# A change to a kernel

A Trainium2 kernel in raw Bass. Each change is traced through the code before it is run; then its result is given, and at the end why.

## The inputs

From the reference program:

~~~python
kernel_name = 'mk_seq_postln_d1_jaxref_r4_5a2d15'
_drawn_inputs = setup_inputs
def setup_inputs(seed: int=0):
    np.random.seed(seed)
    _w = jnp.asarray
    def _L0_attn_setup():
        import jax, jax.numpy as jnp
        import numpy as np
        DIM = 256
        HEADS = 16
        HEAD_DIM = DIM // HEADS
        B, N = (2, 512)
        SCALE = 1.0 / np.float32(np.sqrt(DIM))
        def _split_heads(t):
            b, n, _ = t.shape
            return jnp.moveaxis(t.reshape(b, n, HEADS, HEAD_DIM), 2, 0)
        key = jax.random.key(seed)
        ks = jax.random.split(key, 9)
        s = 0.02
        return {'x': jax.random.normal(ks[0], (B, N, DIM), dtype=jnp.float32), 'Wq': jax.random.normal(ks[1], (DIM, DIM), dtype=jnp.float32) * s, 'bq': jax.random.normal(ks[2], (DIM,), dtype=jnp.float32) * s, 'Wk': jax.random.normal(ks[3], (DIM, DIM), dtype=jnp.float32) * s, 'bk': jax.random.normal(ks[4], (DIM,), dtype=jnp.float32) * s, 'Wv': jax.random.normal(ks[5], (DIM, DIM), dtype=jnp.float32) * s, 'bv': jax.random.normal(ks[6], (DIM,), dtype=jnp.float32) * s, 'Wo': jax.random.normal(ks[7], (DIM, DIM), dtype=jnp.float32) * s, 'bo': jax.random.normal(ks[8], (DIM,), dtype=jnp.float32) * s}
    _L0_attn_in = _L0_attn_setup()
    def _L0_ffn_setup():
        import jax, jax.numpy as jnp
        import numpy as np
        DIM = 256
        HIDDEN = 768
        SCALE = 1.0 / 127.0
        def _dequant(w_int, dtype):
            return w_int.astype(dtype) * jnp.asarray(SCALE, dtype)
        key = jax.random.key(seed)
        k_x, k_g, k_u, k_d = jax.random.split(key, 4)
        x = jax.random.normal(k_x, (4, 512, DIM), dtype=jnp.float32)
        w_gate = jax.random.randint(k_g, (HIDDEN, DIM), -127, 128, dtype=jnp.int32)
        w_up = jax.random.randint(k_u, (HIDDEN, DIM), -127, 128, dtype=jnp.int32)
        w_down = jax.random.randint(k_d, (DIM, HIDDEN), -127, 128, dtype=jnp.int32)
        return {'x': x, 'w_gate': w_gate, 'w_up': w_up, 'w_down': w_down}
    _L0_ffn_in = _L0_ffn_setup()
    _d = {'L0_attn_x': _L0_attn_in['x'], 'L0_attn_Wq': _L0_attn_in['Wq'], 'L0_attn_bq': _L0_attn_in['bq'], 'L0_attn_Wk': _L0_attn_in['Wk'], 'L0_attn_bk': _L0_attn_in['bk'], 'L0_attn_Wv': _L0_attn_in['Wv'], 'L0_attn_bv': _L0_attn_in['bv'], 'L0_attn_Wo': _L0_attn_in['Wo'], 'L0_attn_bo': _L0_attn_in['bo'], 'L0_ffn_w_gate': _L0_ffn_in['w_gate'], 'L0_ffn_w_up': _L0_ffn_in['w_up'], 'L0_ffn_w_down': _L0_ffn_in['w_down']}
    _x0 = _d['L0_attn_x']
    _d['L0_attn_x'] = jax.random.normal(jax.random.fold_in(jax.random.key(seed), 1), (16, 1024, 256), dtype=_x0.dtype)
    del _x0
    return _d
def setup_inputs(seed=0):
    import zlib
    import numpy as np
    out = dict(_drawn_inputs(seed))
    spreads = {}
    factors = {'L0_attn_Wq': 8.0,
     'L0_attn_bq': 8.0,
     'L0_attn_Wk': 8.0,
     'L0_attn_bk': 8.0,
     'L0_attn_Wv': 8.0,
     'L0_attn_bv': 6.011,
     'L0_attn_Wo': 5.493}
    for name, (base, spread) in spreads.items():
        noise = np.random.default_rng([zlib.crc32(name.encode()), seed]).standard_normal(out[name].shape)
        drawn = base * np.exp(spread * noise) if base else spread * noise
        out[name] = jnp.asarray(drawn.astype(out[name].dtype))
    for name, factor in factors.items():
        out[name] = (out[name] * factor).astype(out[name].dtype)
    return out
~~~

## The kernel

This version passes the check below. Parts that the changes do not touch are left out, as marked.

~~~python
from contextlib import ExitStack
import concourse.bass as bass
from concourse import mybir
F32 = mybir.dt.float32
F16 = mybir.dt.float16
BF16 = mybir.dt.bfloat16
I32 = mybir.dt.int32
ALU = mybir.AluOpType
ACT = mybir.ActivationFunctionType
AX_X = mybir.AxisListType.X
RMAX = bass.bass_isa.ReduceOp.max
P = 128
BATCHES = 16
TOKENS = 1024
DIM = 256
HIDDEN = 768
HEADS = 16
HEAD_DIM = DIM // HEADS
TILES = TOKENS // P
CHUNKS = DIM // P
HCHUNKS = HIDDEN // P
HALF = 512
HALVES = TOKENS // HALF
TPH = TILES // HALVES
GROUP = 4
GROUPS = HEADS // GROUP
# ... lines 27 to 39 left out
ROWS = len(Q_PARTS) * HEAD_DIM
SHIFT_ROWS = 3
# ... lines 42 to 53 stand in the diff
POST = len(POST_FILLS)
AT = {what: f for f, what in enumerate(POST_FILLS)}
# ... lines 56 to 58 left out
def build(nc, x, Wq, bq, Wk, bk, Wv, bv, Wo, bo, w_gate, w_up, w_down, out):
    ctx = ExitStack()
    with ctx:
        def sb(name, shape, dt=F32):
            return ctx.enter_context(nc.sbuf_tensor(name, shape, dt))
        def sem(name):
            return ctx.enter_context(nc.semaphore(name))
# ... lines 66 to 70 left out
        x_res = sb("x_res", [P, TILES, DIM])
        xT = sb("xT", [P, CHUNKS, TOKENS])
        parts = sb("parts", [P, 2, 3, TOKENS], BF16)
        rest = sb("rest", [P, 2, HALF])
        squares = sb("squares", [P, 4, TOKENS], BF16)
        inv = sb("inv", [P, HALVES, HALF])
        inv_swapped = sb("inv_swapped", [P, HALVES, HALF])
        outT = sb("outT", [P, GROUPS, TOKENS])
        h32 = sb("h32", [P, 2, HALF])
        WqT = sb("WqT", [P, CHUNKS, DIM])
        WkT = sb("WkT", [P, CHUNKS, DIM])
        WvT = sb("WvT", [P, CHUNKS, DIM])
        WoT = sb("WoT", [P, GROUPS, DIM])
        gateT = sb("gateT", [P, 3, CHUNKS * HIDDEN], BF16)
# ... lines 85 to 91 stand in the diff
        norms = sb("norms", [P, QK])
        norm2 = sb("norm2", [P, 2])
# ... lines 94 to 127 left out
        down_raw = flat[:, 5120:6656].rearrange("p (c n) -> p c n", c=CHUNKS)
        wo_plain = flat[:, 6656:7168]
        w_rest = [flat[:, 7168:7680], flat[:, 7680:8192]]
        psum = ctx.enter_context(nc.psum_tensor("psum", [P, 8, HALF], F32))
        bank = [psum[:, i, :] for i in range(8)]
# ... lines 133 to 138 stand in the diff
        consts_ready = sem("consts_ready")
        pool_step, dve_step = sem("pool_step"), sem("dve_step")
        setup_fill, setup_free = sem("setup_fill"), sem("setup_free")
        x_pre_loaded, x_res_loaded, x_res_biased = sem("x_pre_loaded"), sem("x_res_loaded"), sem("x_res_biased")
        work_fill, work_free = sem("work_fill"), sem("work_free")
        hi_ready, mid_ready, lo_ready, squares_ready = sem("hi_ready"), sem("mid_ready"), sem("lo_ready"), sem("squares_ready")
        parts_stored = [sem("parts_stored0"), sem("parts_stored1")]
        stack_loaded = [sem("stack_loaded0"), sem("stack_loaded1")]
        norm2_ready, norm2_reduced, flag_ready = sem("norm2_ready"), sem("norm2_reduced"), sem("flag_ready")
        gen_fill, gen_free = sem("gen_fill"), sem("gen_free")
        shift_ready, shift_loaded = sem("shift_ready"), sem("shift_loaded")
        scores_ready, probs_ready, pv_done = sem("scores_ready"), sem("probs_ready"), sem("pv_done")
        inv_ready, swapped_ready, acc_free = sem("inv_ready"), sem("swapped_ready"), sem("acc_free")
        post_fill, post_free = sem("post_fill"), sem("post_free")
        x1_hi_ready, tanh_ready, h_hi_ready, h_lo_ready = sem("x1_hi_ready"), sem("tanh_ready"), sem("h_hi_ready"), sem("h_lo_ready")
        stats_ready, rstd_ready, x1_ready, y_ready = sem("stats_ready"), sem("rstd_ready"), sem("x1_ready"), sem("y_ready")
        out_stored = sem("out_stored")
# ... lines 156 to 159 left out
        def _(sp):
            for n, w in enumerate((Wq, Wk, Wv, Wo)):
                sp.dma_start(w4_raw[:, n, :, :], w.rearrange("(c p) k -> p c k", p=P)).then_inc(weights_loaded, 16)
# ... lines 163 to 172 stand in the diff
            for head in range(HEADS):
                c, r = head // CHEADS, (head % CHEADS) * HEAD_DIM
                g, to = head // GROUP, (head % GROUP) * VW + (head % 2) * HEAD_DIM
                sp.dma_start(WoT[to:to + HEAD_DIM, g, :], wo_plain[r:r + HEAD_DIM, c * DIM:(c + 1) * DIM]
                             ).then_inc(wo_placed, 16)
            def store_parts(b, idx):
                sp.wait_ge(lo_ready, QK * b + 2 * idx + 2)
                sp.wait_ge(squares_ready, QK * b + 2 * idx + 2)
                sp.dma_start(parts_dram[b, idx].rearrange("j p n -> p j n"), parts[:, idx % 2, :, :]
                             ).then_inc(parts_stored[idx % 2], 16)
            def load_stack(b, g):
                slot, c, at = g % 2, g // 2, (g % 2) * GROUP
# ... lines 185 to 190 left out
            def load_shift(b, g):
                sp.wait_ge(shift_ready, GROUPS * b + g + 1)
                for r in range(SHIFT_ROWS):
                    sp.dma_start(kstack[ROWS + r:ROWS + r + 1, g % 2, :, :].rearrange("o h (t n) -> o (h t) n", t=TILES),
                                 shift_parts[:, r, :]).then_inc(shift_loaded, 16)
            for idx in range(4):
                store_parts(0, idx)
            for s in range(2):
                sp.wait_ge(parts_stored[s], 32)
            load_stack(0, 0)
            load_shift(0, 0)
# ... lines 202 to 211 stand in the diff
                sp.dma_start(x_res[:, :, :], x_v[b]).then_inc(x_res_loaded, 16)
                load_shift(b, 1)
                if not last:
                    store_parts(b + 1, 0)
                sp.wait_ge(scores_ready, UNITS * b + GROUP * TILES)
                load_stack(b, 2)
                if not last:
# ... lines 219 to 222 left out
                sp.wait_ge(scores_ready, UNITS * b + 2 * GROUP * TILES)
# ... lines 224 to 227 left out
                if not last:
                    sp.wait_ge(scores_ready, UNITS * b + 3 * GROUP * TILES)
                    for s in range(2):
                        sp.wait_ge(parts_stored[s], 32 * (b + 2))
                    load_stack(b + 1, 0)
                    load_shift(b + 1, 0)
                    sp.wait_ge(scores_ready, UNITS * (b + 1))
                    load_stack(b + 1, 1)
                for s in range(2):
                    sp.wait_ge(y_ready, 4 * b + 2 * (s + 1))
# ... lines 238 to 243 left out
            sp.wait_ge(out_stored, 32 * BATCHES)
        @block.gpsimd
        def _(pool):
            step = 0
            def then(ins):
                nonlocal step
                step += 1
                ins.then_inc(pool_step, 1)
                pool.wait_ge(pool_step, step)
            then(nc.gpsimd.memset(ident[:, :], 0.0))
            nc.gpsimd.affine_select(out=ident[:, :], in_=ident[:, :], compare_op=ALU.not_equal, fill=1.0, base=0,
                                    pattern=[[-1, P]], channel_multiplier=1).then_inc(consts_ready, 1)
# ... lines 256 to 259 left out
            nc.gpsimd.affine_select(out=blk, in_=blk, compare_op=ALU.is_ge, fill=0.0, base=HEAD_DIM - 1,
                                    pattern=[[HEAD_DIM, CHEADS], [0, HEAD_DIM]], channel_multiplier=-1
                                    ).then_inc(consts_ready, 1)
            nc.gpsimd.memset(v[:, :, :, HEAD_DIM:2 * HEAD_DIM], 1.0).then_inc(consts_ready, 1)
            nc.gpsimd.memset(WoT[:, :, :], 0.0).then_inc(wo_zeroed, 1)
            then(nc.gpsimd.memset(minus_half[:, :], -0.5))
            then(nc.gpsimd.memset(eps[:, :], EPS))
            then(nc.gpsimd.memset(margin[:, :], NORM_MARGIN))
# ... lines 268 to 282 stand in the diff
                nc.gpsimd.tensor_tensor(norm2_safe[:, :], norm2[:, :], margin[:, :], ALU.mult)
                pool.drain()
                nc.gpsimd.partition_all_reduce(norm2_all[:, :], norm2_safe[:, :], P, RMAX).then_inc(norm2_reduced, 1)
            def make_rstd(b, j, which):
                tiles = slice(2 * j, 2 * j + 2)
                n = TILES * b + 4 * which + j
                pool.wait_ge(stats_ready, n + 1)
                nc.gpsimd.tensor_tensor(vareps[:, tiles], meanvar[:, tiles, 1], eps[:, tiles], ALU.add
                                        ).then_inc(pool_step, 1)
                pool.wait_ge(pool_step, n + 1 + setup_steps)
                nc.gpsimd.tensor_tensor(rstd[:, tiles], vareps[:, tiles], minus_half[:, tiles], ALU.pow
                                        ).then_inc(rstd_ready, 1)
            def batch(b, last):
                pool.wait_ge(x_res_loaded, 16 * (b + 1))
                nc.gpsimd.tensor_tensor(x_res[:, :, :], x_res[:, :, :],
# ... lines 298 to 304 stand in the diff
                    hf, hc = g // HCHUNKS, g % HCHUNKS
                    pool.wait_ge(h_hi_ready, 2 * HCHUNKS * b + g + 1)
                    nc.gpsimd.tensor_tensor(hT[hf][1][:, hc, :], h32[:, g % 2, :], hT[hf][0][:, hc, :], ALU.subtract
# ... lines 308 to 315 stand in the diff
            batch(BATCHES - 1, True)
# ... lines 317 to 334 stand in the diff
                for u in range(UNITS):
                    k, h = u // GROUP, u % GROUP
                    act.wait_ge(scores_ready, UNITS * b + u + 1)
                    if h == 0 and k >= 2:
                        act.wait_ge(pv_done, 2 * STEPS * b + 2 * (k - 1))
                    nc.scalar.activation(probs[:, k % 2, h, :], scores[u % 2].rearrange("p a n -> p (a n)"), ACT.Exp,
# ... lines 341 to 350 stand in the diff
                    act.wait_ge(post_fill, POST * b + f + 1)
                    nc.scalar.activation(x1T[0][:, c, hf * HALF:(hf + 1) * HALF], bank[f % 4], ACT.Copy
                                         ).then_inc(x1_hi_ready, 1)
                def tanh(g):
                    f = AT["gate", g]
                    act.wait_ge(post_fill, POST * b + f + 1)
# ... lines 357 to 366 left out
                for g in range(2 * HCHUNKS):
# ... lines 368 to 370 left out
                    if g == 1:
                        for n in range(2, 4):
# ... lines 373 to 380 stand in the diff
            batch(0, True, False)
            with act.Fori(1, BATCHES - 1) as b:
# ... lines 383 to 385 left out
        def _(dve):
            steps = 0
            def then(ins):
                nonlocal steps
                steps += 1
                ins.then_inc(dve_step, 1)
                dve.wait_ge(dve_step, steps)
            nc.vector.memset(qstack[ROWS:ROWS + SHIFT_ROWS, :, :, :], 1.0).then_inc(consts_ready, 1)
            then(nc.vector.memset(rowmax[:, :], 0.0))
            for f, t in enumerate((wo_plain, WqT, WkT, WvT)):
                dve.wait_ge(setup_fill, f + 1)
                o = t if f == 0 else t[:, :, :].rearrange("p c n -> p (c n)")
                nc.vector.tensor_copy(o, bank[f % 4]).then_inc(setup_free, 1)
# ... lines 399 to 403 left out
            for t in (gateT, upT, downT):
                for i in range(3):
# ... lines 406 to 408 left out
                    ins = nc.vector.tensor_tensor(w_rest[0], bank[f % 4], t[:, 0, cols], ALU.subtract)
                    ins.then_inc(setup_free, 1)
# ... lines 411 to 416 left out
            then(nc.vector.tensor_scalar(wtmp[:, 0:1], wmax[:, 0:1], wmax[:, 1:2], None, ALU.mult))
            then(nc.vector.reciprocal(wtmp[:, 1:2], wtmp[:, 0:1]))
            then(nc.vector.tensor_scalar(h_scale[:, :], wtmp[:, 1:2], H_SCALE, None, ALU.mult))
            then(nc.vector.tensor_scalar(down_scale[:, :], wtmp[:, 0:1], 0.5 * W_SCALE ** 3 / H_SCALE, None, ALU.mult))
# ... lines 421 to 434 stand in the diff
                        dve.wait_ge(lo_ready, QK * b + j - 1)
# ... lines 436 to 459 stand in the diff
                                        ALU.is_ge).then_inc(flag_ready, 1)
            general = dve.alloc_register("dve_general")
            def prepare_shift(n, first=False):
                with dve.If_eq(general, 1):
                    dve.sem_inc(gen_free, 2)
                    with dve.Fori(0, GROUP) as h:
                        for w in range(TILES * HALVES):
                            dve.wait_ge(gen_fill, GEN_FILL * n + TILES * HALVES * h + w + 1)
                            nc.vector.tensor_reduce(halfmax[:, bass.ds(TILES * HALVES * h + w, 1)], bank[RING + w % 2],
                                                    AX_X, ALU.max).then_inc(gen_free, 1)
                    dve.drain()
                    nc.vector.tensor_reduce(rowmax[:, 0:GROUP * TILES],
                                            halfmax[:, :].rearrange("p (n f) -> p n f", f=HALVES), AX_X, ALU.max
                                            ).then_inc(gen_free, 1)
                    R = GROUP * TILES
                    dve.wait_ge(gen_fill, GEN_FILL * (n + 1))
                    nc.vector.tensor_scalar(shift[0:R, 0, :], bank[RING][0:R, 0:P], -1.0, None, ALU.mult)
                    dve.drain()
                    if not first:
                        dve.wait_ge(shift_loaded, 16 * SHIFT_ROWS * n)
                    nc.vector.tensor_copy(shift_parts[:, 0, :], shift[0:R, 0, :])
                    dve.drain()
                    nc.vector.tensor_tensor(shift[0:R, 1, :], shift[0:R, 0, :], shift_parts[:, 0, :], ALU.subtract)
                    dve.drain()
                    nc.vector.tensor_copy(shift_parts[:, 1, :], shift[0:R, 1, :])
                    dve.drain()
                    nc.vector.tensor_tensor(shift_parts[:, 2, :], shift[0:R, 1, :], shift_parts[:, 1, :],
                                            ALU.subtract).then_inc(shift_ready, 1)
                with dve.Else():
                    dve.sem_inc(gen_free, GEN_FREE)
                    if not first:
                        dve.wait_ge(shift_loaded, 16 * SHIFT_ROWS * n)
                    nc.vector.memset(shift_parts[:, :, :], 0.0).then_inc(shift_ready, 1)
            swap = [(i + HEAD_DIM) % VW for i in range(VW)]
            def take_group(b, g):
                for hf in range(HALVES):
                    n = 2 * GROUPS * b + 2 * g + hf + 1
                    dve.wait_ge(pv_done, 2 * STEPS * b + 2 * (TILES * (g + 1) - 1) + hf + 1)
                    nc.vector.reciprocal(inv[:, hf, :], bank[ACC + hf]).then_inc(inv_ready, 1)
                    dve.drain()
                    nc.vector.stream_shuffle(inv_swapped[:, hf, :], inv[:, hf, :], swap).then_inc(swapped_ready, 1)
                    dve.wait_ge(swapped_ready, n)
                    nc.vector.tensor_tensor(outT[:, g, hf * HALF:(hf + 1) * HALF], bank[ACC + hf],
                                            inv_swapped[:, hf, :], ALU.mult).then_inc(acc_free, 1)
            def add_and_stats(b, what, j, scale):
                f = AT[what, j]
                tiles = x_res[:, 2 * j:2 * j + 2, :].rearrange("p t d -> p (t d)")
                dve.wait_ge(post_fill, POST * b + f + 1)
                nc.vector.scalar_tensor_tensor(out=tiles, in0=bank[f % 4], scalar=scale, in1=tiles, op0=ALU.mult,
                                               op1=ALU.add).then_inc(post_free, 1)
# ... lines 510 to 512 left out
                dve.drain()
                for i in range(2):
                    ins = nc.vector.bn_aggr(meanvar[:, 2 * j + i, :], stats[:, 2 * j + i, :])
                ins.then_inc(stats_ready, 1)
            def normalise(b, j, which, done):
                dve.wait_ge(rstd_ready, TILES * b + 4 * which + j + 1)
                for i in range(2):
                    t = 2 * j + i
                    ins = nc.vector.tensor_scalar(x_res[:, t, :], x_res[:, t, :], meanvar[:, t, 0:1],
                                                  rstd[:, t:t + 1], ALU.subtract, ALU.mult)
                ins.then_inc(done, 1)
            def post(b):
# ... lines 525 to 530 left out
                def gate(g):
                    f = AT["gate", g]
                    dve.wait_ge(tanh_ready, 2 * HCHUNKS * b + g + 1)
                    nc.vector.scalar_tensor_tensor(out=gated[g % 2], in0=tanh_out[g % 2], scalar=1.0, in1=bank[f % 4],
                                                   op0=ALU.add, op1=ALU.mult).then_inc(post_free, 1)
                    dve.wait_ge(post_fill, POST * b + f + 2)
                    dve.wait_ge(post_free, POST * b + f + 1)
                    if g >= 2:
                        dve.wait_ge(h_lo_ready, 2 * HCHUNKS * b + g - 1)
# ... lines 540 to 546 stand in the diff
                        normalise(b, j - 1, 0, x1_ready)
                normalise(b, 3, 0, x1_ready)
# ... lines 549 to 555 left out
                for j in range(4):
                    add_and_stats(b, "down", j, down_scale[:, 0:1])
                    if j >= 1:
# ... lines 559 to 564 stand in the diff
                        dve.wait_ge(flag_ready, b + 2)
                    if k % TILES == 0 and k:
                        take_group(b, k // TILES - 1)
                    if k == RELOAD and not last:
# ... lines 569 to 585 stand in the diff
            prepare_shift(0, True)
            batch(0, True, False)
            with dve.Fori(1, BATCHES - 1) as b:
                batch(b, False, False)
# ... lines 590 to 596 stand in the diff
            pe.wait_ge(consts_ready, 4)
            pe.wait_ge(weights_loaded, 16 * 4)
            tiles = []
            for n in (3, 0, 1, 2):
                tiles += [w4_raw[:, n, o, k * P:(k + 1) * P] for k in range(CHUNKS) for o in range(CHUNKS)]
            for raw in (gate_raw, up_raw):
                tiles += [raw[:, hc, k * P:(k + 1) * P] for k in range(CHUNKS) for hc in range(HCHUNKS)]
            tiles += [down_raw[:, c, hc * P:(hc + 1) * P] for hc in range(HCHUNKS) for c in range(CHUNKS)]
            fills = len(tiles) // 4
            for f in range(fills):
                if f == 4:
                    pe.wait_ge(wmax_ready, 1)
                if f >= 4:
                    pe.wait_ge(setup_free, f - 3)
# ... lines 611 to 647 stand in the diff
                slot = g % 2
                kflat = kstack[0:ROWS, slot, :, :].rearrange("r h n -> r (h n)")
                qflat = qstack[0:ROWS, slot, :, :].rearrange("r h n -> r (h n)")
                with pe.If_eq(general, 1):
                    with pe.Fori(0, GROUP) as h:
                        for w in range(TILES * HALVES):
                            t, hf = w // HALVES, w % HALVES
                            if w == 0:
                                stack_here(n, slot, b, g)
                                pe.wait_ge(work_free, work_done)
                            pe.wait_ge(gen_free, GEN_FREE * n + TILES * HALVES * h + w + 1)
                            mm(bank[RING + w % 2], kflat[:, bass.ds(TOKENS * h + P * t, P)],
                               qflat[:, bass.ds(TOKENS * h + HALF * hf, HALF)], True, True).then_inc(gen_fill, 1)
                    pe.wait_ge(gen_free, GEN_FREE * (n + 1))
                    flip(bank[RING][:, 0:P], rowmax[:, :]).then_inc(gen_fill, 1)
                    pe.wait_ge(shift_ready, n + 1)
# ... lines 664 to 672 stand in the diff
                    if t == 0 and h == 0:
                        stack_here(GROUPS * b + g, g % 2, b, g)
                        pe.wait_ge(shift_loaded, 16 * SHIFT_ROWS * (GROUPS * b + g + 1))
                    if u >= 2:
                        pe.wait_ge(probs_ready, UNITS * b + u - 1)
                    for hf in range(HALVES):
                        ins = mm(scores[u % 2][:, hf, :], qstack[:, g % 2, h, t * P:(t + 1) * P],
                                 kstack[:, g % 2, h, hf * HALF:(hf + 1) * HALF], True, True)
                    ins.then_inc(scores_ready, 1)
                def products(k, hf):
                    g, t = k // TILES, k % TILES
                    if hf == 0:
                        pe.wait_ge(probs_ready, UNITS * b + GROUP * (k + 1))
                    if t == 0 and (g >= 1 or not first):
                        pe.wait_ge(acc_free, 2 * GROUPS * b + 2 * (g - 1) + hf + 1)
                    for h in range(GROUP):
                        at = (h % 2) * HEAD_DIM
# ... lines 690 to 696 stand in the diff
                    if k:
                        products(k - 1, 0)
# ... lines 699 to 702 left out
                    if k == RELOAD and not last:
                        pe.reg_load(general, flag[0:1, 0:1])
# ... lines 705 to 726 stand in the diff
                        return POST * b + f + 1
                    for what, n in POST_FILLS[AT["gate", 0]:]:
                        f = AT[what, n]
                        o = bank[f % 4]
                        pe.wait_ge(post_free, POST * b + f - 3)
                        if what == "x1T":
                            ins = flip_x1(f, n)
                        elif what in ("gate", "up"):
# ... lines 735 to 739 left out
                            for m, (k, i, part) in enumerate(terms):
                                at = k * HIDDEN + hc * P
                                ins = mm(o, w[:, part, at:at + P], x1T[i][:, k, hf * HALF:(hf + 1) * HALF],
                                         m == 0, m == len(terms) - 1)
                        else:
                            hf = n // 2
                            pe.wait_ge(h_lo_ready, 2 * HCHUNKS * b + HCHUNKS * (hf + 1))
                            for s in range(2):
# ... lines 748 to 750 left out
                                for m, (hc, i, part) in enumerate(terms):
                                    ins = mm(o[:, s * DIM:(s + 1) * DIM], hT[hf][i][:, hc, t * P:(t + 1) * P],
                                             downT[:, part, hc * DIM:(hc + 1) * DIM], m == 0, m == len(terms) - 1)
                        ins.then_inc(post_fill, 1)
                def flip_x1(f, n):
                    hf, c = n // 2, n % 2
                    pe.wait_ge(x1_ready, 4 * b + 2 * hf + 2)
# ... lines 758 to 773 stand in the diff
                    flip_x1(f, n).then_inc(post_fill, 1)
                with pe.If_eq(wide_weights, 1):
# ... lines 776 to 788 stand in the diff
                attention(b, first, last)
                post(b, last)
# ... lines 791 to 811 left out
~~~

## The check

Each version is built for the chip and then run in the instruction-level simulator with its race detector on. The run must end, and the outputs must be finite and agree with the reference within bounds. A version can fail by a data race, a semaphore race, a deadlock, NaN or inf, wrong values, a read of memory that it has not written, or a refusal by the build. The simulator fills memory that was never written with NaN and refuses most reads of bytes that still belong to an earlier tile. The race detector takes semaphore waits and drains, with what follows from them, as order. Queue order serves between TensorE's matmuls and transposes, except in the row-tile case below; on another engine it does not order a compute instruction's write after an earlier compute instruction's read, whatever the distance. It also counts as data races, when nothing orders them, two engines on one PSUM bank and 32-partition quadrant, reads included; two matmuls from different row tiles of one tiling mode into one bank and quadrant; and two Pool instructions in which different Q7 cores both read or both write the same 16 partitions, the cores being counted from each operand's start partition. A wait on an engine's compute instruction covers its earlier compute instructions. Most reads of SBUF or PSUM bytes last written under another tensor's name are refused, padding included.

## Change 1, to the kernel above

~~~diff
--- before.py
+++ after.py
@@ -42,12 +42,21 @@
 UNITS = HEADS * TILES
 STEPS = GROUPS * TILES
 PREPARE = 4
-T0, QK0, N0, V0, WORK = 0, 4, 12, 20, 24
-QK = N0 - QK0
-STEP_OF = {**{T0 + i: 2 + i for i in range(4)}, **{QK0 + i: 6 + i for i in range(8)},
-           **{N0 + i: 15 + i for i in range(8)}}
+QK = 8
+NEXT_ITEMS = ([(-1, "xT", 0), (-1, "xT", 1), (0, "xT", 2), (0, "xT", 3)] + [(2 + j, "qk", j) for j in range(QK)]
+              + [(16 + j // 2, "norm", j) for j in range(QK)] + [(STEPS, "v", j) for j in range(4)])
+OUT_ITEMS = [(TILES * (g + 1) + 3 + j, "out", 4 * g + j) for g in range(GROUPS - 1) for j in range(4)]
+FIRST = [item[1:] for item in NEXT_ITEMS]
+ITEMS = sorted(NEXT_ITEMS + OUT_ITEMS, key=lambda item: item[0])
+LAST_ITEMS = OUT_ITEMS
 DECIDE = 24
 RELOAD = 28
+def base(b):
+    return len(FIRST) + len(ITEMS) * b
+def place(items, kind, n):
+    return [item[-2:] for item in items].index((kind, n))
+def before(items, step):
+    return sum(item[0] < step for item in items)
 POST_FILLS = ([("out", j) for j in range(4)] + [("x1T", 0), ("x1T", 1)]
               + [(w, g) for g in range(2) for w in ("gate", "up")] + [("x1T", 2), ("x1T", 3)]
               + [(w, g) for g in range(2, 2 * HCHUNKS) for w in ("gate", "up")] + [("down", j) for j in range(4)])
@@ -85,7 +94,7 @@
         upT = sb("upT", [P, 3, CHUNKS * HIDDEN], BF16)
         downT = sb("downT", [P, 3, HCHUNKS * DIM], BF16)
         bqk = sb("bqk", [P, 4])
-        bv_all = sb("bv_all", [P, DIM])
+        bv_col = sb("bv_col", [P, CHUNKS])
         bo_all = sb("bo_all", [P, DIM])
         ident = sb("ident", [P, P])
         blocks = sb("blocks", [P, P], BF16)
@@ -133,6 +142,7 @@
         scores = [psum[:, 2 * s:2 * s + 2, :] for s in range(2)]
         ACC, RING = 4, 6
         parts_dram = nc.dram_tensor("parts_dram", (BATCHES, 4, 3, P, TOKENS), BF16, kind="Internal").ap()
+        bv_spread, wo_bv_made, bo_ready = sem("bv_spread"), sem("wo_bv_made"), sem("bo_ready")
         weights_loaded, ints_loaded, biases_loaded = sem("weights_loaded"), sem("ints_loaded"), sem("biases_loaded")
         wmax_ready, wmax_reduced, wide_ready = sem("wmax_ready"), sem("wmax_reduced"), sem("wide_ready")
         wo_zeroed, wo_placed = sem("wo_zeroed"), sem("wo_placed")
@@ -163,10 +173,10 @@
             for dst, w in ((gate_raw, w_gate), (up_raw, w_up), (down_raw, w_down)):
                 sp.dma_start(dst.bitcast(I32), w.rearrange("(c p) k -> p c k", p=P)).then_inc(ints_loaded, 16)
             sp.dma_start(x_pre[:, :, :], x_v[0]).then_inc(x_pre_loaded, 16)
-            with nc.allow_non_contiguous_dma(reason="two bias vectors, once"):
+            with nc.allow_non_contiguous_dma(reason="three bias vectors, once"):
                 sp.dma_start(bqk[:, 0:2], bq.rearrange("(c p) -> p c", p=P)).then_inc(biases_loaded, 16)
+                sp.dma_start(bv_col[:, :], bv.rearrange("(c p) -> p c", p=P)).then_inc(biases_loaded, 16)
                 sp.dma_start(bqk[:, 2:4], bk.rearrange("(c p) -> p c", p=P)).then_inc(biases_loaded, 16)
-            sp.dma_start(bv_all[:, :], bv.partition_broadcast(P)).then_inc(biases_loaded, 16)
             sp.dma_start(bo_all[:, :], bo.partition_broadcast(P)).then_inc(biases_loaded, 16)
             sp.wait_ge(setup_free, 4)
             sp.wait_ge(wo_zeroed, 1)
@@ -202,10 +212,10 @@
             load_stack(0, 1)
             def batch(b, first, last):
                 if not last:
-                    if not first:
-                        sp.wait_ge(work_fill, WORK * b + QK0)
+                    if first:
+                        sp.wait_ge(work_fill, place(FIRST, "xT", 3) + 1)
                     else:
-                        sp.wait_ge(work_fill, QK0)
+                        sp.wait_ge(work_fill, base(b - 1) + place(ITEMS, "xT", 3) + 1)
                     sp.dma_start(x_pre[:, :, :], x_v[b + 1]).then_inc(x_pre_loaded, 16)
                 if not first:
                     sp.wait_ge(out_stored, 32 * b)
@@ -268,15 +278,13 @@
             pool.wait_ge(wmax_ready, 1)
             nc.gpsimd.partition_all_reduce(wmax_all[:, :], wmax[:, :], P, RMAX).then_inc(wmax_reduced, 1)
             setup_steps = step
-            def split(b, first):
+            def split(b):
                 for j in range(QK):
                     s, idx, hf = j % 2, j // 2, j % 2
                     cols = slice(hf * HALF, (hf + 1) * HALF)
                     pool.wait_ge(mid_ready, QK * b + j + 1)
                     nc.gpsimd.tensor_tensor(parts[:, idx % 2, 2, cols], rest[:, s, :], parts[:, idx % 2, 1, cols],
                                             ALU.subtract).then_inc(lo_ready, 1)
-                    if j == 0 and not first:
-                        pool.wait_ge(work_free, WORK * (b - 1) + V0)
                     nc.gpsimd.tensor_tensor(squares[:, idx, cols], parts[:, idx % 2, 0, cols],
                                             parts[:, idx % 2, 0, cols], ALU.mult).then_inc(squares_ready, 1)
                 pool.wait_ge(norm2_ready, b + 1)
@@ -298,7 +306,7 @@
                                         bo_all[:, :].unsqueeze(1).to_broadcast([P, TILES, DIM]), ALU.add
                                         ).then_inc(x_res_biased, 1)
                 if not last:
-                    split(b + 1, False)
+                    split(b + 1)
                 for j in range(4):
                     make_rstd(b, j, 0)
                 for g in range(2 * HCHUNKS):
@@ -308,8 +316,8 @@
                                             ).then_inc(h_lo_ready, 1)
                 for j in range(4):
                     make_rstd(b, j, 1)
-            pool.wait_ge(biases_loaded, 64)
-            split(0, True)
+            split(0)
+            pool.wait_ge(bo_ready, 1)
             batch(0, False)
             with pool.Fori(1, BATCHES - 1) as b:
                 batch(b, False)
@@ -317,18 +325,27 @@
         @block.scalar
         def _(act):
             act.wait_ge(biases_loaded, 64)
-            def hi(b, j, first):
-                idx, hf, f = j // 2, j % 2, QK0 + j
-                act.wait_ge(work_fill, WORK * b + f + 1)
+            def hi(b, j, start, at, first):
+                idx, hf = j // 2, j % 2
+                act.wait_ge(work_fill, start + at + 1)
                 if hf == 0 and not (first and idx < 2):
                     act.wait_ge(parts_stored[idx % 2], 32 * b + 16 * (idx // 2))
-                nc.scalar.activation(parts[:, idx % 2, 0, hf * HALF:(hf + 1) * HALF], bank[RING + f % 2],
+                nc.scalar.activation(parts[:, idx % 2, 0, hf * HALF:(hf + 1) * HALF], bank[RING + at % 2],
                                      ACT.Identity, bias=bqk[:, idx:idx + 1]).then_inc(hi_ready, 1)
-            def mid(b, j):
+            def mid(j, n):
                 idx, hf = j // 2, j % 2
-                act.wait_ge(work_free, WORK * b + QK0 + j + 1)
+                act.wait_ge(work_free, n + 1)
                 nc.scalar.activation(parts[:, idx % 2, 1, hf * HALF:(hf + 1) * HALF], rest[:, j % 2, :],
                                      ACT.Copy).then_inc(mid_ready, 1)
+            def copy_v(j, start, at):
+                act.wait_ge(work_fill, start + at + 1)
+                for i in range(2):
+                    vt = v[:, 2 * j + i, :, :].rearrange("p r (e d) -> p r e d", e=3)
+                    ins = nc.scalar.activation(
+                        vt[:, :, 0:3:2, :],
+                        bank[RING + at % 2][:, i * DIM:(i + 1) * DIM].rearrange("p (r e d) -> p r e d", e=2, d=HEAD_DIM),
+                        ACT.Copy)
+                ins.then_inc(work_free, 1)
             def attention(b, first, last):
                 if not first:
                     act.wait_ge(post_free, POST * b)
@@ -341,10 +358,16 @@
                                          scale=SCORE_SCALE).then_inc(probs_ready, 1)
                     if last:
                         continue
-                    if h == 1 and k - 1 - STEP_OF[QK0] in range(QK):
-                        hi(b + 1, k - 1 - STEP_OF[QK0], False)
-                    if h == 3 and k - 1 - STEP_OF[QK0] in range(QK):
-                        mid(b + 1, k - 1 - STEP_OF[QK0])
+                    for n, (s, kind, j) in enumerate(ITEMS):
+                        if kind == "qk" and s == k - 1:
+                            if h == 1:
+                                hi(b + 1, j, base(b), n, False)
+                            if h == 3:
+                                mid(j, base(b) + n)
+                if not last:
+                    act.wait_ge(pv_done, 2 * STEPS * (b + 1))
+                    for j in range(4):
+                        copy_v(j, base(b), place(ITEMS, "v", j))
             def post(b):
                 def x1_hi(n):
                     f, hf, c = AT["x1T", n], n // 2, n % 2
@@ -373,8 +396,10 @@
                             x1_hi(n)
                 h_hi(2 * HCHUNKS - 1)
             for j in range(QK):
-                hi(0, j, True)
-                mid(0, j)
+                hi(0, j, 0, place(FIRST, "qk", j), True)
+                mid(j, place(FIRST, "qk", j))
+            for j in range(4):
+                copy_v(j, 0, place(FIRST, "v", j))
             def batch(b, first, last):
                 attention(b, first, last)
                 post(b)
@@ -421,14 +446,20 @@
             then(nc.vector.tensor_reduce(wtmp[:, 2:3], wmax[:, :], AX_X, ALU.max))
             nc.vector.tensor_scalar(wide[:, :], wtmp[:, 2:3], W_EXACT, None, ALU.is_gt).then_inc(wide_ready, 1)
             dve.wait_ge(biases_loaded, 64)
-            def take_work(b, f, first):
-                o = bank[RING + f % 2]
-                if f < QK0:
-                    hf, c = (f - T0) // 2, (f - T0) % 2
-                    dve.wait_ge(work_fill, WORK * b + f + 1)
+            dve.wait_ge(consts_ready, 4)
+            for c in range(CHUNKS):
+                ins = nc.vector.tensor_scalar(rest[:, 0, c * P:(c + 1) * P], ident[:, :], 0.0, bv_col[:, c:c + 1],
+                                              ALU.mult, ALU.add)
+            ins.then_inc(bv_spread, 1)
+            dve.wait_ge(wo_bv_made, 1)
+            nc.vector.tensor_tensor(bo_all[:, :], bank[ACC][:, 0:DIM], bo_all[:, :], ALU.add).then_inc(bo_ready, 1)
+            def take_work(b, kind, j, n, bank_of, first):
+                o = bank[RING + bank_of]
+                if kind == "xT":
+                    hf, c = j // 2, j % 2
+                    dve.wait_ge(work_fill, n + 1)
                     nc.vector.tensor_copy(xT[:, c, hf * HALF:(hf + 1) * HALF], o).then_inc(work_free, 1)
-                elif f < N0:
-                    j = f - QK0
+                elif kind == "qk":
                     idx, hf = j // 2, j % 2
                     dve.wait_ge(hi_ready, QK * b + j + 1)
                     if j >= 2 or not first:
@@ -436,24 +467,20 @@
                     nc.vector.scalar_tensor_tensor(out=rest[:, j % 2, :], in0=o, scalar=bqk[:, idx:idx + 1],
                                                    in1=parts[:, idx % 2, 0, hf * HALF:(hf + 1) * HALF],
                                                    op0=ALU.add, op1=ALU.subtract).then_inc(work_free, 1)
-                elif f < V0:
-                    dve.wait_ge(work_fill, WORK * b + f + 1)
-                    nc.vector.tensor_reduce(norms[:, f - N0:f - N0 + 1], o, AX_X, ALU.max).then_inc(work_free, 1)
-                    if f == V0 - 1:
-                        dve.wait_ge(work_free, WORK * b + V0)
+                elif kind == "norm":
+                    dve.wait_ge(work_fill, n + 1)
+                    nc.vector.tensor_reduce(norms[:, j:j + 1], o, AX_X, ALU.max).then_inc(work_free, 1)
+                    if j == QK - 1:
+                        dve.wait_ge(work_free, n + 1)
                         nc.vector.tensor_reduce(norm2[:, :], norms[:, :].rearrange("p (t j) -> p t j", t=2), AX_X,
                                                 ALU.max).then_inc(norm2_ready, 1)
-                else:
-                    if first and f == V0:
-                        dve.wait_ge(consts_ready, 4)
-                    dve.wait_ge(work_fill, WORK * b + f + 1)
-                    for i in range(2):
-                        vt = v[:, 2 * (f - V0) + i, :, :].rearrange("p r (e d) -> p r e d", e=3)
-                        ins = nc.vector.tensor_tensor(
-                            vt[:, :, 0:3:2, :],
-                            o[:, i * DIM:(i + 1) * DIM].rearrange("p (r e d) -> p r e d", e=2, d=HEAD_DIM),
-                            bv_all[:, :].rearrange("p (r e d) -> p r e d", e=2, d=HEAD_DIM), ALU.add)
-                    ins.then_inc(work_free, 1)
+                elif kind == "out":
+                    if j == 0:
+                        dve.wait_ge(x_res_biased, b + 1)
+                    dve.wait_ge(work_fill, n + 1)
+                    i = 2 * (j % 4)
+                    tiles = x_res[:, i:i + 2, :].rearrange("p t d -> p (t d)")
+                    nc.vector.tensor_tensor(tiles, o, tiles, ALU.add).then_inc(work_free, 1)
             def decide(b):
                 dve.wait_ge(norm2_reduced, b + 1)
                 nc.vector.tensor_scalar(flag[:, :], norm2_all[:, 0:1], norm2_all[:, 1:2], NORM_LIMIT, ALU.mult,
@@ -540,7 +567,6 @@
                     nc.vector.scalar_tensor_tensor(out=h32[:, g % 2, :], in0=gated[g % 2], scalar=h_scale[:, 0:1],
                                                    in1=bank[(f + 1) % 4], op0=ALU.mult, op1=ALU.mult
                                                    ).then_inc(post_free, 1)
-                dve.wait_ge(x_res_biased, b + 1)
                 for j in range(4):
                     add_and_stats(b, "out", j, 1.0)
                     if j >= 1:
@@ -559,6 +585,12 @@
                         normalise(b, j - 1, 1, y_ready)
                 normalise(b, 3, 1, y_ready)
             def batch(b, first, last):
+                items = LAST_ITEMS if last else ITEMS
+                def take_items(step):
+                    for n, (s, kind, j) in enumerate(items):
+                        if s == step:
+                            take_work(b if kind == "out" else b + 1, kind, j, base(b) + n, n % 2, False)
+                take_items(-1)
                 for k in range(STEPS):
                     if k == DECIDE and not last:
                         decide(b + 1)
@@ -569,17 +601,11 @@
                         dve.reg_load(general, flag[0:1, 0:1])
                     if k % TILES == PREPARE and not (last and k // TILES == GROUPS - 1):
                         prepare_shift(GROUPS * b + k // TILES + 1)
-                    if not last:
-                        for f in range(V0):
-                            if STEP_OF[f] == k:
-                                take_work(b + 1, f, False)
+                    take_items(k)
                 take_group(b, GROUPS - 1)
-                if not last:
-                    for f in range(V0, WORK):
-                        take_work(b + 1, f, False)
                 post(b)
-            for f in range(WORK):
-                take_work(0, f, True)
+            for n, (kind, j) in enumerate(FIRST):
+                take_work(0, kind, j, n, n % 2, True)
             decide(0)
             dve.wait_ge(flag_ready, 1)
             dve.reg_load(general, flag[0:1, 0:1])
@@ -590,7 +616,7 @@
             batch(BATCHES - 1, False, True)
         @block.tensor
         def _(pe):
-            def mm(o, lhsT, rhs, start, stop, skip=False):
+            def mm(o, lhsT, rhs, start, stop):
                 return nc.tensor.matmul(o, lhsT, rhs, start=start, stop=stop)
             def flip(o, src):
                 return nc.tensor.transpose(o, src, ident[:, :])
@@ -611,37 +637,50 @@
                 for i in range(4):
                     ins = flip(bank[f % 4][:, i * P:(i + 1) * P], tiles[4 * f + i])
                 ins.then_inc(setup_fill, 1)
+            pe.wait_ge(bv_spread, 1)
+            for c in range(CHUNKS):
+                ins = mm(bank[ACC][:, 0:DIM], rest[:, 0, c * P:(c + 1) * P], wo_plain[:, c * DIM:(c + 1) * DIM],
+                         c == 0, c == CHUNKS - 1)
+            ins.then_inc(wo_bv_made, 1)
             general = pe.alloc_register("pe_general")
             wide_weights = pe.alloc_register("pe_wide")
-            def do_work(b, f, first):
-                o = bank[RING + f % 2]
-                if f >= 2 or not first:
-                    pe.wait_ge(work_free, WORK * b + f - 1)
-                if f < QK0:
-                    hf, c = (f - T0) // 2, (f - T0) % 2
-                    if f == T0:
+            def do_work(b, kind, j, n, bank_of, xT_done, first=False):
+                o = bank[RING + bank_of]
+                if not first:
+                    pe.wait_ge(work_free, n - 1)
+                if kind == "xT":
+                    hf, c = j // 2, j % 2
+                    if j == 0:
                         pe.wait_ge(x_pre_loaded, 16 * (b + 1))
                     for i in range(TPH):
                         ins = flip(o[:, i * P:(i + 1) * P], x_pre[:, hf * TPH + i, c * P:(c + 1) * P])
-                elif f < N0:
-                    idx, hf = (f - QK0) // 2, (f - QK0) % 2
+                elif kind == "qk":
+                    idx, hf = j // 2, j % 2
                     w, c = (WqT, WkT)[idx // 2], idx % 2
-                    if f == QK0:
-                        pe.wait_ge(work_free, WORK * b + QK0)
+                    if j == 0:
+                        pe.wait_ge(work_free, xT_done)
                     for k in range(CHUNKS):
                         ins = mm(o, w[:, k, c * P:(c + 1) * P], xT[:, k, hf * HALF:(hf + 1) * HALF],
                                  k == 0, k == CHUNKS - 1)
-                elif f < V0:
-                    j = f - N0
+                elif kind == "norm":
                     pe.wait_ge(squares_ready, QK * b + j + 1)
                     ins = mm(o, blocks[:, :], squares[:, j // 2, (j % 2) * HALF:(j % 2 + 1) * HALF], True, True)
-                else:
+                elif kind == "v":
                     for i in range(2):
-                        t = 2 * (f - V0) + i
+                        t = 2 * j + i
                         for k in range(CHUNKS):
                             ins = mm(o[:, i * DIM:(i + 1) * DIM], xT[:, k, t * P:(t + 1) * P], WvT[:, k, :],
                                      k == 0, k == CHUNKS - 1)
+                elif kind == "out":
+                    ins = project(b, j // 4, j % 4, o)
                 ins.then_inc(work_fill, 1)
+            def project(b, g, j, o):
+                if j % 2 == 0:
+                    pe.wait_ge(acc_free, 2 * GROUPS * b + 2 * g + j // 2 + 1)
+                for i in range(2):
+                    t = 2 * j + i
+                    ins = mm(o[:, i * DIM:(i + 1) * DIM], outT[:, g, t * P:(t + 1) * P], WoT[:, g, :], True, True)
+                return ins
             def stack_here(n, slot, b, g):
                 pe.wait_ge(stack_loaded[slot], 16 * LOADS * (2 * b + g // 2 + 1))
             def prepare_shift(n, b, g, work_done):
@@ -664,9 +703,15 @@
                 with pe.Else():
                     pe.sem_inc(gen_fill, GEN_FILL)
             def attention(b, first, last):
+                items = LAST_ITEMS if last else ITEMS
+                def do_items(step):
+                    for n, (s, kind, j) in enumerate(items):
+                        if s == step:
+                            do_work(b if kind == "out" else b + 1, kind, j, base(b) + n, n % 2,
+                                    base(b) + place(ITEMS, "xT", 3) + 1)
+                do_items(-1)
                 if not first:
                     pe.wait_ge(post_free, POST * b)
-                pe.wait_ge(work_free, WORK * (b + 1))
                 def score(u):
                     k, h = u // GROUP, u % GROUP
                     g, t = k // TILES, k % TILES
@@ -690,7 +735,6 @@
                         ins = mm(bank[ACC + hf][VW * h:VW * (h + 1), :], v[:, t, (g * GROUP + h) // 2, at:at + VW],
                                  probs[:, k % 2, h, hf * HALF:(hf + 1) * HALF], t == 0, t == TILES - 1)
                     ins.then_inc(pv_done, 1)
-                done = 0
                 for k in range(STEPS):
                     score(GROUP * k)
                     score(GROUP * k + 1)
@@ -705,22 +749,24 @@
                     g = k // TILES
                     if k % TILES == PREPARE and not (last and g == GROUPS - 1):
                         nb = b if g < GROUPS - 1 else b + 1
-                        prepare_shift(GROUPS * b + g + 1, nb, (g + 1) % GROUPS, WORK * (b + 1) + done)
-                    if not last:
-                        for f in range(V0):
-                            if STEP_OF[f] == k:
-                                do_work(b + 1, f, False)
-                                done = f + 1
-                        if k == RELOAD - 1:
-                            pe.wait_ge(flag_ready, b + 2)
-                if not last:
-                    do_work(b + 1, V0, False)
-                    do_work(b + 1, V0 + 1, False)
+                        prepare_shift(GROUPS * b + g + 1, nb, (g + 1) % GROUPS, base(b) + before(items, k))
+                    do_items(k)
+                    if k == RELOAD - 1 and not last:
+                        pe.wait_ge(flag_ready, b + 2)
                 products(STEPS - 1, 0)
                 products(STEPS - 1, 1)
-                if not last:
-                    do_work(b + 1, V0 + 2, False)
-                    do_work(b + 1, V0 + 3, False)
+                def tail(j):
+                    if not last:
+                        n = place(items, "v", j)
+                        do_work(b + 1, "v", j, base(b) + n, n % 2, None)
+                tail(0)
+                tail(1)
+                pe.wait_ge(probs_ready, UNITS * (b + 1))
+                for j in range(4):
+                    project(b, GROUPS - 1, j, bank[j]).then_inc(post_fill, 1)
+                    if j == 1:
+                        tail(2)
+                        tail(3)
             def post(b, last):
                 def feed_forward(w_parts):
                     def ready(f):
@@ -758,16 +804,6 @@
                     for i in range(TPH):
                         ins = flip(bank[f % 4][:, i * P:(i + 1) * P], x_res[:, hf * TPH + i, c * P:(c + 1) * P])
                     return ins
-                pe.wait_ge(probs_ready, UNITS * (b + 1))
-                for j in range(4):
-                    if j % 2 == 0:
-                        pe.wait_ge(acc_free, 2 * GROUPS * b + 2 * (GROUPS - 1) + j // 2 + 1)
-                    for i in range(2):
-                        t = 2 * j + i
-                        for g in range(GROUPS):
-                            ins = mm(bank[j][:, i * DIM:(i + 1) * DIM], outT[:, g, t * P:(t + 1) * P], WoT[:, g, :],
-                                     g == 0, g == GROUPS - 1)
-                    ins.then_inc(post_fill, 1)
                 for n in range(2):
                     f = AT["x1T", n]
                     pe.wait_ge(post_free, POST * b + f - 3)
@@ -776,13 +812,13 @@
                     feed_forward(3)
                 with pe.Else():
                     feed_forward(1)
-            for f in range(WORK):
-                do_work(0, f, True)
+            for n, (kind, j) in enumerate(FIRST):
+                do_work(0, kind, j, n, n % 2, place(FIRST, "xT", 3) + 1, first=n < 2)
             pe.wait_ge(wide_ready, 1)
             pe.wait_ge(flag_ready, 1)
             pe.reg_load(wide_weights, wide[0:1, 0:1])
             pe.reg_load(general, flag[0:1, 0:1])
-            prepare_shift(0, 0, 0, WORK)
+            prepare_shift(0, 0, 0, base(0))
             pe.wait_ge(setup_free, fills)
             pe.wait_ge(wo_placed, 16 * HEADS)
             def batch(b, first, last):
~~~

### Trace

1. Hunks in order.
 - Constants: `T0..WORK` and `STEP_OF` become the lists `FIRST`, `ITEMS`, `LAST_ITEMS`, with `base`, `place` and `before`.
 - `bv_all` becomes `bv_col`, and semaphores `bv_spread`, `wo_bv_made`, `bo_ready` are added.
 - SP: `bv_col` is loaded, and the `x_pre` reload has a new `work_fill` target.
 - Pool: `split` loses its `work_free` wait; `bo_ready` replaces `biases_loaded`.
 - ACT: `hi` and `mid` are re-indexed; new `copy_v` reads banks 6/7, writes `v` and increments `work_free`.
 - DVE: spreads bv into `rest`, updates `bo_all`, and `take_work` gains "out" and loses V.
 - PE: the bv product goes to bank 4; `do_work` is re-indexed; `project` is per group; `tail` places V work around the last projection.

2. Lists. `FIRST` has 4 xT (0..3), 8 qk (4..11), 8 norm (12..19), 4 v (20..23), so 24 items. `ITEMS` adds 12 outs, making 36. Their steps are 11..14, 19..22 and 27..30; norms run at 16..19 and v is last at step 32. So `base(b)` = 24 + 36b: 24 for b=0, 60 for b=1, 564 for b=15. In `ITEMS`, v0 is local index 32 and the item before it, index 31, is out 11 at step 30. `n % 2` alternates banks 6 and 7 and `base` is even, so parity carries over.

3. bv setup. `biases_loaded` still receives four DMAs of 16, matching 64. `bv_col` is written by SP before DVE reads it. Does `rest` hold anything unwritten when PE reads it? DVE writes columns 0..255 from `ident` × 0.0 + bv after `consts_ready` 4, and PE waits for `bv_spread`. `wo_plain` was written by an earlier DVE copy, and a wait on an engine's compute instruction covers its earlier compute instructions. Row m of the product is sum bv[k]·WoT[k,n], equal on all partitions. DVE waits for `wo_bv_made`, adds into `bo_all` (one PSUM input), then signals `bo_ready`; Pool waits for it before using `bo_all`. Later writes of `rest` by DVE follow its `wo_bv_made` wait. Algebraically, probabilities sum to one, so moving bv through Wo is right. These lines hold together.

4. `squares` without its wait. Can Pool overwrite `squares` for b+1 while PE norm matmuls of b read them? Pool waits for `mid_ready`, ACT's `mid` for DVE's qk increment, and DVE had waited for `work_fill` of the earlier norms. That chain suffices, given trustworthy counts.

5. `project` per group. `acc_free` is 8b + 2g + j//2 + 1, i.e. half 0 for j=0,1 and half 1 for j=2,3, matching `take_group`. Out 0 of g=0 is at k=11, after `take_group(b, 0)` at k=8. DVE waits for `x_res_biased` b+1 at j=0 of every group, then adds the bank into `x_res`. Group 3 goes to banks 0..3 after `probs_ready` 128(b+1), so the Exp reads are finished. The sum over groups is complete.

6. `work_free` now has two incrementing engines. DVE increments for xT, qk, norm and out; ACT's `copy_v` ends with `ins.then_inc(work_free, 1)`. Every waiter treats the value as "items 0..value-1 are free". Are increments of the two engines ordered at the handover?
 Prologue by hand:
 - PE, norm 7, n=19, bank 7: waits `work_free` ≥ 18, fills, making `work_fill` 20.
 - PE, v0, n=20, bank 6: waits `work_free` ≥ 19, so items 0..18 are free. It fills, making `work_fill` 21.
 - ACT, `copy_v(0)`: `act.wait_ge(work_fill, start + at + 1)` is 21. It copies bank 6 and increments `work_free`.
 - DVE, norm 7: waits `work_fill` ≥ 20, reduces bank 7, increments `work_free`.
 ACT's last wait covers PE's v0, which knows of item 18 only. Nothing makes ACT's increment follow DVE's increment for item 19.

7. Who waits for the value in doubt? PE at v1, n=21, bank 7: `pe.wait_ge(work_free, n - 1)` is ≥ 20. With 19 counted, the twentieth increment may be DVE's norm 7 or ACT's v0. If ACT's comes first, PE writes bank 7 while DVE reduces it. DVE's own `dve.wait_ge(work_free, n + 1)` is also 20: it is meant to confirm that `norms[:, 7]` has landed, yet ACT's v0 increment can meet it. Both are waits that different increments can meet.

8. Could another edge order them? ACT before `copy_v(0)` ran `mid(7)`, which waits `work_free` ≥ 12 only. Each `copy_v` in the prologue has no other wait. PE's `squares_ready` concerns Pool. DVE has no wait on ACT between norm 7's fill and its increment. No edge is found.

9. The same seam inside a batch, b=0: out 11 is n=24+31=55, bank 7; v0 is n=56, bank 6. `tail(0)` waits ≥ 55 and fills; ACT waits `pv_done` 64 and `work_fill` 57. `pv_done` comes from PE products, whose last steps need `probs_ready` and not DVE's step 30. Hence ACT's increment and DVE's for n=55 are unordered, and `tail(1)`, n=57, waits ≥ 56. The extra `pv_done` wait protects `v`, not the counter. The reverse seam also exists: v3 (n=23) is freed by ACT, xT 0 of the next work (n=24) by DVE after a fill needing only ≥ 23, and xT 1 waits ≥ 24.

10. Remaining places. `xT` overwriting at step -1: DVE waits for a PE fill queued after the v matmuls, so those reads are covered. `copy_v` writes SBUF fp32 `v` from PSUM in disjoint columns from the 1.0 fill, legal for ScalarE. SP's `x_pre` target for b=0 is 4, for b=1 it is 24+3+1=28, the fill of xT 3 for batch 1's work; that was issued in batch 0, whereas b=1 reloads for batch 2.

11. Check of that last count: at batch b=1 the needed fill is for x[1], read in batch 0 at base(0)+3, giving 28. `base(b - 1) + place(ITEMS, "xT", 3) + 1` is exactly that, so x[2] may then load. Good.

12. Deadlock or wrong values? On the usual timing every fill has a taker and totals agree: 24 then 36 per batch, 12 in the last. The arithmetic is sound too. The fault met first is the prologue's `work_free` at 20, shared by DVE's norm 7 and ACT's v0 with no order between them. The bank 7 overwrite is its consequence, so a data race is the second possibility. The forecast is a semaphore race.

Verdict before the run: it fails with a semaphore race (chance of passing: 7 in 100).

### Result

The version failed with a semaphore race.

~~~text
SemaphoreRace: Activation (I-926) increments semaphore 120:work_free from 20 to 21 and is not ordered after DVE (I-2666)'s wait for it >= 20, which can be met by DVE (I-2664) (incremented it to 20) and also by this update: on hardware the wait may pass after either.
~~~

## Trying a fix

Steps 6 and 7 found it: DVE's wait for 20 is norm 7's `n + 1`, DVE's I-2664 supplies 20, and Activation's I-926 is `copy_v`'s 20-to-21 increment. Both handovers of `work_free`, including step 9's reverse one, need the taker to wait for the previous count.

~~~diff
--- before.py
+++ after.py
@@ -339,4 +339,6 @@
                                      ACT.Copy).then_inc(mid_ready, 1)
             def copy_v(j, start, at):
+                if j == 0:
+                    act.wait_ge(work_free, start + at)
                 act.wait_ge(work_fill, start + at + 1)
                 for i in range(2):
@@ -590,4 +592,6 @@
                     for n, (s, kind, j) in enumerate(items):
                         if s == step:
+                            if n == 0:
+                                dve.wait_ge(work_free, base(b))
                             take_work(b if kind == "out" else b + 1, kind, j, base(b) + n, n % 2, False)
                 take_items(-1)
~~~

ACT now increments after all 20 prologue items or, in a batch, `base(b) + 32`; DVE resumes after `base(b)`, in the last batch too, where out 0 comes first. Every increment follows its predecessor, so later ones are safe for each wait. Neither wait closes a cycle: DVE frees out 11 without `copy_v`, and ACT frees v3 before its post work. Left-out aliases and faults hidden behind this early failure are the remaining risk. Chance of passing: 85 in 100.

The patched version passed the check.

The run confirms the repair in the simulator; the patched version was not run on a chip. The patch cures the fault and keeps V on ACT. No run tested either wait alone. It adds order: `copy_v(0)` cannot start before DVE frees the item before it, nor DVE's first item of batch 0 before the prologue's v3 is copied. The try says that both handovers need a wait, but the reverse one needs it only in batch 0. From batch 1 on, DVE's post work of the batch before has waited for `tanh_ready`, which ACT's post work gives after `copy_v(3)` (the increment itself is in left-out lines). The forecast's "all 20 prologue items" is wrong: `FIRST` has 24, of which 20 precede v0.

## Why change 1 failed

The deciding rule comes from the message: a wait that different increments can meet proves neither. A later increment is safe when it is ordered after the wait or after the increments that the wait counted. Before the change DVE also took V, and the printed `work_free` increments were all DVE's.

A chip would be exposed too (not run). DVE could read `norms[:, 7]` early, and the Trainium skill's VectorE page measures same-engine reads after writes coming back stale without a semaphore. PE could also write bank 7 under DVE's read, which the PSUM page calls a collision.

The trace in hindsight. The forecast was right. Steps 6 and 7 decided it, and step 7 named the very wait in the message, `dve.wait_ge(work_free, n + 1)` at 20.

Step 5 is false in "at j=0 of every group". The out items carry `4 * g + j`, so `if j == 0` holds only for out 0, once a batch.

Step 10 calls `v` "fp32", but its declaration is left out.

The result settles the doubt over the handover from norm 7 to v0. The bank 7 overwrite of step 7 and both seams of step 9 were not reported. The patched version closes them: ACT waits for the count before v0, and DVE waits for `base(b)` before the first item of each batch, so PE's waits at v1 and xT 1 can no longer be met by the wrong engine's increment.

To carry over. When a change moves some consumers of a shared ring to another engine but keeps one release semaphore, check at each handover whether either engine's increment can meet a wait meant for the other's, including the consumer's wait on its own increment.
